# A change to a kernel

A Trainium2 kernel in raw Bass. Each change is traced through the code before it is run; then its result is given, and at the end why.

## The inputs

From the reference program:

~~~python
kernel_name = 'mk_adj_ffn_d4_adj_r2_1bdf22'
~~~

The reference program's inputs, by name, type and shape:

~~~text
x: float32 [16, 512, 128]
adj: int32 [16, 512, 512]
nodemask: float32 [16, 512]
L0_gnn_W: float32 [128, 128]
L0_gnn_a: float32 [256, 1]
L0_ffn_W_in: float32 [128, 644]
L0_ffn_conv_w: float32 [384, 4]
L0_ffn_conv_b: float32 [384]
L0_ffn_dt_bias: float32 [4]
L0_ffn_A_log: float32 [4]
L0_ffn_D: float32 [4]
L0_ffn_norm_w: float32 [256]
L0_ffn_W_out: float32 [256, 128]
L0_ffn_W_lin: float32 [128, 128]
L0_ffn_b_lin: float32 [128]
L1_gnn_W: float32 [128, 128]
L1_gnn_a: float32 [256, 1]
L1_ffn_router_w: float32 [8, 128]
L1_ffn_w1: float32 [8, 128, 128]
L1_ffn_b1: float32 [8, 128]
L1_ffn_w2: float32 [8, 128, 128]
L1_ffn_b2: float32 [8, 128]
L2_gnn_W: float32 [128, 128]
L2_gnn_a: float32 [256, 1]
L2_ffn_Wg: float32 [128, 8]
L2_ffn_bg: float32 [8]
L2_ffn_W1: float32 [8, 128, 512]
L2_ffn_b1: float32 [8, 512]
L2_ffn_W2: float32 [8, 512, 128]
L2_ffn_b2: float32 [8, 128]
L3_gnn_W: float32 [128, 128]
L3_gnn_b: float32 [128]
L3_gnn_a: float32 [4, 64]
L3_ffn_Wr: float32 [128, 8]
L3_ffn_br: float32 [8]
L3_ffn_ln_g: float32 [8, 128]
L3_ffn_ln_b: float32 [8, 128]
L3_ffn_W1: float32 [8, 128, 512]
L3_ffn_b1: float32 [8, 512]
L3_ffn_W2: float32 [8, 512, 128]
L3_ffn_b2: float32 [8, 128]
~~~

## The kernel

This version passes the check below. Parts that the changes do not touch are left out, as marked.

~~~python
import numpy as np
import concourse.bass as bass
from concourse import mybir
from contextlib import ExitStack
F32 = mybir.dt.float32
F32R = mybir.dt.float32r
BF16 = mybir.dt.bfloat16
I32 = mybir.dt.int32
U32 = mybir.dt.uint32
ALU = mybir.AluOpType
ACT = mybir.ActivationFunctionType
AX = mybir.AxisListType
B, N, D = 16, 512, 128
P = 128
R = N // P
PAIRS = B // 2
E = 8
LN_EPS = 1e-5
SLOPE = 0.2
MASKED = -float(2 ** 53)
def pairs(eng, body):
    body(0)
    with eng.Fori(1, PAIRS - 1) as pair:
        body(pair)
    body(PAIRS - 1)
def wait(eng, sem, value):
    if isinstance(value, int) and value <= 0:
        return
    eng.wait_ge(sem, value)
def layer_semaphores(nc, ctx, name):
# ... lines 31 to 34 left out
    def sem(n):
        made.append(nc.alloc_semaphore(name=f"{name}_{n}"))
        return made[-1]
    ctx.callback(clear)
    return sem
def alone(eng, passed):
    eng.sem_inc(passed, 1)
class Chain:
    def __init__(self, eng, sem, per_pair):
        self.eng, self.sem, self.per_pair = eng, sem, per_pair
        self.base, self.count, self.before = 0, 0, 0
    def pair(self, pair):
        self.base, self.count = pair * self.per_pair + self.before, 0
    def end_pair(self):
        assert self.count == self.per_pair, f"chain {self.count}"
    def link(self, ins):
        self.count += 1
        ins.then_inc(self.sem, 1)
# ... lines 53 to 61 stand in the diff
            return ctx.enter_context(nc.sbuf_tensor(f"{name}_{n}", shape, dt))
# ... lines 63 to 118 stand in the diff
            if load:
                x_in, adj, nm = load
                x_v = x_in.rearrange("b (r p) d -> p (b r) d", p=P)
                adj_v = adj.rearrange("b (r p) j -> p (b r) j", p=P)
# ... lines 123 to 129 stand in the diff
                    sp.dma_start(bias_row[:, r, :], bias.partition_broadcast(P)).then_inc(w_loaded, 16)
            if load:
                sp.dma_start(nm_sb[:, :], nm).then_inc(w_loaded, 16)
                def load_adj(pair, half):
# ... lines 134 to 147 stand in the diff
                        load_adj(pair, half)
                for half in range(2):
                    store_mask(PAIRS - 1, half)
# ... lines 151 to 198 stand in the diff
                act.wait_ge(xT_ready, 2 * pair + half + 1)
                nc.scalar.copy(xT[:, half, :], ps_xT[:, :]).then_inc(xT_copied, 1)
# ... lines 201 to 260 stand in the diff
                if load:
                    dve.wait_ge(x_loaded[0], 16)
                    if not (isinstance(pair, int) and pair == 0):
# ... lines 264 to 485 stand in the diff
    NG = E * HC
    LAG = 2
    LATE = LAG + 1
    unit = NG // 8
    S_TRANSPOSE, S_LOGITS, S_TOP, S_TANH, S_COMBINE_W, S_COMB_T, S_COMB_SPLIT = [unit * k for k in range(7)]
    S_OUT = LATE + 2
    S_UPDATE = S_OUT + 1
    S_STATS, S_NORM, S_NORM2 = unit + 1, 5 * unit, 7 * unit
    Hs = F32R if split_h else F32
    HR = 2 if split_h else 4
    ctx = ExitStack()
    with ctx:
        def sb(n, shape, dt=F32):
            return ctx.enter_context(nc.sbuf_tensor(f"{name}_{n}", shape, dt))
        def pb(n):
            return ctx.enter_context(nc.psum_tensor(f"{name}_{n}", [P, 512], F32))
        sem = layer_semaphores(nc, ctx, name)
# ... lines 503 to 511 left out
        with ExitStack() as setup:
            def ssb(n, shape, dt=F32):
                return setup.enter_context(nc.sbuf_tensor(f"{name}_{n}", shape, dt))
# ... lines 515 to 519 left out
            small_loaded, staged = sem("small_loaded"), [sem("staged0"), sem("staged1")]
            split_done, scaled, bias_mm, zeroed, w2_high = [sem(n) for n in ("w_split", "scaled", "bias_mm", "zeroed", "w2_high")]
            with nc.Block() as block:
# ... lines 523 to 528 left out
                def _(sp):
                    for dst, src in small:
                        sp.dma_start(dst, src).then_inc(small_loaded, 16)
                    for e in range(E):
                        wait(sp, split_done, 2 * e - 1)
                        sp.dma_start(stage[:, 0, :], w1[e]).then_inc(staged[0], 16)
                        wait(sp, split_done, 2 * e)
# ... lines 536 to 543 left out
                def _(dve):
# ... lines 545 to 548 left out
                    for e in range(E):
# ... lines 550 to 561 left out
                        if split_h:
                            nc.vector.tensor_copy(w2v, stage[:, 1, :]).then_inc(w2_high, 1)
                            dve.wait_ge(w2_high, e + 1)
                            nc.vector.tensor_tensor(w2l[:, e, :, :].rearrange("p c d -> p (c d)"), stage[:, 1, :],
                                                    w2v.bitcast(F32), ALU.subtract).then_inc(split_done, 1)
# ... lines 567 to 581 left out
        stats, aggr, rstd = sb("stats", [P, 2, R, 6]), sb("aggr", [P, 2, R, 2]), sb("rstd", [P, 2, R])
        xn = sb("xn", [P, 2, R, P])
        xT = sb("xT", [P, N])
# ... lines 585 to 604 left out
        ps_w, ps_xT, ps_small, ps_out = pb("ps_w"), pb("ps_xT"), pb("ps_small"), pb("ps_out")
        stats_ready, rstd_ready, xn_ready = sem("stats_ready"), sem("rstd_ready"), sem("xn_ready")
        stats2_ready, rstd2_ready, xn2_ready = sem("stats2_ready"), sem("rstd2_ready"), sem("xn2_ready")
        xT_ready, xT_copied = sem("xT_ready"), sem("xT_copied")
# ... lines 609 to 612 left out
        out_ready, x_done = sem("out_ready"), sem("x_done")
        dve_chain, pool_chain = sem("dve_chain"), sem("pool_chain")
        def steps(pair, half):
            first = isinstance(pair, int) and pair == 0 and half == 0
# ... lines 617 to 626 left out
            def rstd_of(pair, half):
                b = 2 * pair + half
                pool.wait_ge(stats_ready, b + 1)
                chain.link(nc.gpsimd.tensor_tensor(rstd[:, half, :], aggr[:, half, :, 1], env["eps"][:, :], ALU.add))
                nc.gpsimd.tensor_tensor(rstd[:, half, :], rstd[:, half, :], env["minus_half"][:, :], ALU.pow)\
                  .then_inc(rstd_ready, 1)
# ... lines 633 to 641 left out
                chain.link(nc.gpsimd.tensor_tensor(rstd2[:, :], aggr2[:, :, 1], env["eps"][:, :], ALU.add))
# ... lines 643 to 745 left out
            def normalize(pair, half):
                b = 2 * pair + half
                dve.wait_ge(rstd_ready, b + 1)
                wait(dve, xT_ready, b - 1)
                for r in range(R):
                    ins = nc.vector.tensor_scalar(xn[:, half, r, :], X[:, bass.ds(b * N + r * D, D)],
                                                  aggr[:, half, r, 0:1], rstd[:, half, r:r + 1], ALU.subtract, ALU.mult)
                ins.then_inc(xn_ready, 1)
# ... lines 754 to 979 left out
def mamba_layer(nc, env, name, w_in, conv_w, conv_b, dt_bias, a_log, d_skip, norm_w, w_out_t, w_lin, b_lin):
    X, ident = env["X"], env["ident"]
    INNER, STATE, HEADS, HEAD, TAPS = 256, 64, 4, 64, 4
# ... lines 983 to 985 left out
    PAD = 4
    RH = R * HEADS
    ctx = ExitStack()
    with ctx:
        def sb(n, shape, dt=F32):
            return ctx.enter_context(nc.sbuf_tensor(f"{name}_{n}", shape, dt))
        def pb(n):
            return ctx.enter_context(nc.psum_tensor(f"{name}_{n}", [P, 512], F32))
        sem = layer_semaphores(nc, ctx, name)
# ... lines 995 to 1010 left out
            zeros = ssb("zeros", [P, PAD])
# ... lines 1012 to 1066 left out
        stats, aggr, rstd = sb("stats", [P, 2, R, 6]), sb("aggr", [P, 2, R, 2]), sb("rstd", [P, 2, R])
        xn = sb("xn", [P, 2, R, P])
        xT = sb("xT", [P, N])
# ... lines 1070 to 1076 left out
        rest, exp_rest = sb("rest", [P, RH]), sb("exp_rest", [P, RH])
# ... lines 1078 to 1090 left out
        ps_bc, ps_c1, ps_c2, ps_s, ps_small, ps_c3 = [pb(n) for n in ("ps_bc", "ps_c1", "ps_c2", "ps_s", "ps_small", "ps_c3")]
# ... lines 1092 to 1102 left out
            def body(pair):
                for half in range(2):
                    first = isinstance(pair, int) and pair == 0 and half == 0
                    last = isinstance(pair, int) and pair == PAIRS - 1 and half == 1
                    nxt = (pair, 1) if half == 0 else (pair + 1, 0)
                    for r in range(R):
                        body_of(pair, half, r, first, last, nxt)
# ... lines 1110 to 1113 left out
            def rstd_of(pair, half):
                b = 2 * pair + half
                pool.wait_ge(stats_ready, b + 1)
                chain.link(nc.gpsimd.tensor_tensor(rstd[:, half, :], aggr[:, half, :, 1], env["eps"][:, :], ALU.add))
                nc.gpsimd.tensor_tensor(rstd[:, half, :], rstd[:, half, :], env["minus_half"][:, :], ALU.pow)\
                  .then_inc(rstd_ready, 1)
# ... lines 1120 to 1152 left out
            def body(pair):
                chain.pair(pair)
                inner(pair)
                if not (isinstance(pair, int) and pair == PAIRS - 1):
                    chain.end_pair()
# ... lines 1158 to 1160 left out
            def copy_xT(b):
                act.wait_ge(f_ready, b * FU + 1)
                wait(act, x_split, b)
                wait(act, f_ready, (b - 1) * FU + FU)
                nc.scalar.copy(xT[:, :], ps_f[0][:, :]).then_inc(f_read, 1)
# ... lines 1166 to 1401 left out
            def body(pair):
                chain.pair(pair)
                inner(pair)
                if not (isinstance(pair, int) and pair == PAIRS - 1):
                    chain.end_pair()
# ... lines 1407 to 1410 left out
        def _(pe):
# ... lines 1412 to 1506 left out
            def step(pair, half, r, first, last, nxt):
# ... lines 1508 to 1526 left out
def build(nc, a, out, layers=range(8), only_load=None):
    ctx = ExitStack()
    with ctx:
        X = ctx.enter_context(nc.sbuf_tensor("X", [P, B * N], F32))
        ident = ctx.enter_context(nc.sbuf_tensor("ident", [P, P], F32))
        minus_half = ctx.enter_context(nc.sbuf_tensor("minus_half", [P, R], F32))
        ident_zero, ident_done = (ctx.enter_context(nc.semaphore(n)) for n in ("ident_zero", "ident_done"))
        dve_passed, pool_passed = (ctx.enter_context(nc.semaphore(n)) for n in ("dve_passed", "pool_passed"))
        out_stored = ctx.enter_context(nc.semaphore("out_stored"))
        mask_dram = nc.dram_tensor("mask_dram", [B, P, R * N], BF16, kind="Internal").ap()
        eps = ctx.enter_context(nc.sbuf_tensor("eps", [P, R], F32))
        env = {"X": X, "ident": ident, "minus_half": minus_half, "eps": eps, "mask_dram": mask_dram,
               "dve_passed": dve_passed, "pool_passed": pool_passed}
        with nc.Block() as block:
            @block.gpsimd
            def _(pool):
                nc.gpsimd.memset(minus_half[:, :], -0.5)
                nc.gpsimd.memset(eps[:, :], LN_EPS)
                nc.gpsimd.memset(ident[:, :], 0.0).then_inc(ident_zero, 1)
# ... lines 1546 to 1551 left out
        else:
            gnn_layer(nc, env, "g0", a["L0_gnn_W"], a["L0_gnn_Wt"], a["L0_gnn_A"], 1, elu=True,
                      node_mask=True, load=(a["x"], a["adj"], a["nodemask"]))
# ... lines 1555 to 1574 left out
        with nc.Block() as block:
            @block.sync
            def _(sp):
                out_v = out.rearrange("b (r p) d -> p (b r) d", p=P)
                sp.dma_start(out_v, X[:, :].rearrange("p (t d) -> p t d", d=D)).then_inc(out_stored, 16)
                sp.wait_ge(out_stored, 16)
def _layout(inputs):
    arrays = {k: np.ascontiguousarray(v) for k, v in inputs.items()}
    arrays["nodemask"] = np.ascontiguousarray(inputs["nodemask"].reshape(B * R, P).T)
    for l in range(4):
        w, a = arrays.pop(f"L{l}_gnn_W"), arrays.pop(f"L{l}_gnn_a")
        if l >= 2:
            w = w.T
# ... lines 1588 to 1597 stand in the diff
    arrays["L0_ffn_conv_w"] = np.ascontiguousarray(arrays["L0_ffn_conv_w"].T)
    arrays["L0_ffn_W_out_t"] = np.ascontiguousarray(arrays.pop("L0_ffn_W_out").T)
    arrays["L1_ffn_router_w"] = np.ascontiguousarray(arrays["L1_ffn_router_w"].T)
    for l in (1, 2, 3):
        name = f"L{l}_ffn_b1"
        arrays[name] = np.ascontiguousarray(arrays[name].reshape(-1, P).T)
        arrays[f"L{l}_ffn_b2"] = np.ascontiguousarray(arrays[f"L{l}_ffn_b2"].T)
    for name in ("L3_ffn_ln_g", "L3_ffn_ln_b"):
        arrays[name] = np.ascontiguousarray(arrays[name].T)
# ... lines 1607 to 1618 left out
~~~

## The check

Each version is built for the chip and then run in the instruction-level simulator with its race detector on. The run must end, and the outputs must be finite and agree with the reference within bounds. A version can fail by a data race, a semaphore race, a deadlock, NaN or inf, wrong values, a read of memory that it has not written, or a refusal by the build. The simulator fills memory that was never written with NaN and refuses most reads of bytes that still belong to an earlier tile. The race detector takes semaphore waits and drains, with what follows from them, as order. Queue order serves between TensorE's matmuls and transposes, except in the row-tile case below; on another engine it does not order a compute instruction's write after an earlier compute instruction's read, whatever the distance. It also counts as data races, when nothing orders them, two engines on one PSUM bank and 32-partition quadrant, reads included; two matmuls from different row tiles of one tiling mode into one bank and quadrant; and two Pool instructions in which different Q7 cores both read or both write the same 16 partitions, the cores being counted from each operand's start partition. A wait on an engine's compute instruction covers its earlier compute instructions. Most reads of SBUF or PSUM bytes last written under another tensor's name are refused, padding included.

## Change 1, to the kernel above

~~~diff
--- before.py
+++ after.py
@@ -53,9 +53,15 @@
         self.eng.wait_ge(self.sem, self.base + self.count)
     def end_prologue(self):
         self.before, self.count = self.count, 0
-def gnn_layer(nc, env, name, w, wt, a_cols, heads, elu=False, node_mask=None, bias=None, load=None):
+def gnn_layer(nc, env, name, w, wt, a_pad, heads, elu=False, node_mask=None, bias=None, load=None):
     X, ident, mask_dram = env["X"], env["ident"], env["mask_dram"]
     C = D // heads
+    T = heads * R
+    Z_AT, LEAKY_AT, COPY_AT, ATTEND_AT = 5, 4, -1, -2
+    STATS_AT, NORM_AT, XT_AT, ROWS_AT, SPLIT_AT, SIDES_AT, WH_AT = 12, 11, 10, 9, 8, 7, 2
+    MASK_AT = 7
+    FINISH_AT, ELU_AT, UPDATE_AT = -(T + 2), -(T + 3), -(T + 4)
+    TAIL = T + 4
     ctx = ExitStack()
     with ctx:
         def sb(n, shape, dt=F32):
@@ -63,56 +69,70 @@
         def pb(n):
             return ctx.enter_context(nc.psum_tensor(f"{name}_{n}", [P, 512], F32))
         sem = layer_semaphores(nc, ctx, name)
-        w_sb, wt_sb, a_sb = sb("w", [P, D]), sb("wt", [P, D]), sb("a", [P, 2 * heads])
-        wa = sb("wa", [P, 2 * heads])
-        wt_bc = sb("wt_bc", [P, heads, P])
-        stats, aggr = sb("stats", [P, 2, R, 6]), sb("aggr", [P, 2, R, 2])
-        rstd = sb("rstd", [P, 2, R])
+        w_sb, wt_sb, a_sb = sb("w", [P, D]), sb("wt", [P, D]), sb("a", [P, P])
+        wa = sb("wa", [P, P])
+        st_const = sb("st_const", [P, 1])
+        row_lo, row_hi = sb("row_lo", [P, 1]), sb("row_hi", [P, 1])
+        head_lo, head_hi = sb("head_lo", [P, heads]), sb("head_hi", [P, heads])
+        stats, aggr, rstd = sb("stats", [P, 2, R, 6]), sb("aggr", [P, 2, R, 2]), sb("rstd", [P, 2, R])
         xn = sb("xn", [P, 2, R, P])
         xT = sb("xT", [P, 2, N])
         wh = sb("wh", [P, 2, R, D])
-        s_col = sb("s_col", [P, 2, R, heads])
-        tm = sb("tm", [P, 2, R, N])
-        tmax = sb("tmax", [P, 2, R])
-        z_max, top = sb("z_max", [P, R]), sb("top", [P, R])
-        c1, c2 = sb("c1", [P, 2, R]), sb("c2", [P, 2, R])
-        e1, e2 = sb("e1", [P, 2, N]), sb("e2", [P, 2, N])
-        prob = sb("prob", [P, 2, N])
-        probT = sb("probT", [P, 2, R, P])
-        rowsum = sb("rowsum", [P, 2, R, heads])
-        rinv = sb("rinv", [P, R, heads])
+        rows = sb("rows", [P, N], F32R)
+        lhs, rhs = sb("lhs", [P, 2, heads, N], F32R), sb("rhs", [P, 2, N], F32R)
+        score = sb("score", [P, 2, R, N])
+        z_max, z_low, neg_top = sb("z_max", [P, 2, R]), sb("z_low", [P, R]), sb("neg_top", [P, 2, R])
+        prob, probT = sb("prob", [P, R, N]), sb("probT", [P, R, R, P])
+        rowsum, rinv = sb("rowsum", [P, 2, R, heads]), sb("rinv", [P, R, heads])
         att = sb("att", [P, 2, N])
         neg, eneg = sb("neg", [P, N]), sb("eneg", [P, N])
+        mask = sb("mask", [P, 2, R * N], BF16)
         if bias is not None:
-            bias_col = sb("bias_col", [P, 1])
-            bias_lhs = sb("bias_lhs", [P, P])
-            bias_row = sb("bias_row", [P, R, D])
-            st_const = sb("st_const", [P, 2 * heads])
-            s_const = sb("s_const", [P, heads])
-        mask = sb("mask", [P, 2, R * N], BF16)
+            bias_col, bias_row = sb("bias_col", [P, 1]), sb("bias_row", [P, R, D])
         if load:
-            adj_in = sb("adj_in", [P, 2, R, N], I32)
-            nm_sb = sb("nm", [P, B * R])
-        ps_xT, ps_wh, ps_s, ps_out = pb("ps_xT"), pb("ps_wh"), pb("ps_s"), pb("ps_out")
-        ps_t = [pb(f"ps_t{i}") for i in range(2)]
+            adj_in, nm_sb = sb("adj_in", [P, 2, R, N], I32), sb("nm", [P, B * R])
+        ps_xT, ps_wh = pb("ps_xT"), pb("ps_wh")
+        ps_out = [pb(f"ps_out{i}") for i in range(2)]
+        ps_z = [pb(f"ps_z{i}") for i in range(2)]
         ps_pT = [pb(f"ps_pT{i}") for i in range(2)]
-        w_loaded, wa_done, wa_copied, setup_done = sem("w_loaded"), sem("wa_done"), sem("wa_copied"), sem("setup_done")
+        w_loaded, wa_done, wa_copied, consts = [sem(n) for n in ("w_loaded", "wa_done", "wa_copied", "consts")]
         stats_ready, rstd_ready, xn_ready = sem("stats_ready"), sem("rstd_ready"), sem("xn_ready")
-        xT_ready, xT_copied = sem("xT_ready"), sem("xT_copied")
-        wh_ready, wh_copied = sem("wh_ready"), sem("wh_copied")
-        t_ready, bias_ready, exps_ready = sem("t_ready"), sem("bias_ready"), sem("exps_ready")
-        prob_ready, pT_ready, pT_copied = sem("prob_ready"), sem("pT_ready"), sem("pT_copied")
-        out_done, out_used, neg_ready, eneg_ready = sem("out_done"), sem("out_used"), sem("neg_ready"), sem("eneg_ready")
-        att_ready, x_done = sem("att_ready"), sem("x_done")
+        xT_ready, xT_copied, wh_ready, wh_copied = [sem(n) for n in ("xT_ready", "xT_copied", "wh_ready", "wh_copied")]
+        rows_ready, rows_split, sides_ready = sem("rows_ready"), sem("rows_split"), sem("sides_ready")
+        z_ready, scored, leaky_done, top_ready = sem("z_ready"), sem("scored"), sem("leaky_done"), sem("top_ready")
+        prob_ready, pT_ready, pT_copied, out_done = [sem(n) for n in ("prob_ready", "pT_ready", "pT_copied", "out_done")]
+        out_used, neg_ready, eneg_ready, att_ready, x_done = [
+            sem(n) for n in ("out_used", "neg_ready", "eneg_ready", "att_ready", "x_done")]
         dve_chain, pool_chain = sem("dve_chain"), sem("pool_chain")
         if load:
-            x_loaded = [sem("x_loaded0"), sem("x_loaded1")]
-            adj_loaded = [sem("adj_loaded0"), sem("adj_loaded1")]
-            mask_done = sem("mask_done")
-            mask_stored = [sem("mask_stored0"), sem("mask_stored1")]
+            x_loaded, adj_loaded = [sem("x_loaded0"), sem("x_loaded1")], [sem("adj_loaded0"), sem("adj_loaded1")]
+            mask_done, mask_stored = sem("mask_done"), [sem("mask_stored0"), sem("mask_stored1")]
         else:
             mask_loaded = [sem("mask_loaded0"), sem("mask_loaded1")]
-            half_free = sem("half_free")
+        def tile_at(pair, half, k, ahead):
+            turn, rest = divmod(half * T + k + ahead, 2 * T)
+            if isinstance(pair, int) and not 0 <= pair + turn < PAIRS:
+                return None
+            return pair + turn, rest // T, rest % T // R, rest % R
+        def graph_at(pair, half, k, ahead):
+            t = tile_at(pair, half, k, ahead)
+            return t[:2] if t and t[2:] == (0, 0) else None
+        def tile_number(pair, half, h, r):
+            return (2 * pair + half) * T + h * R + r
+        def walk(eng, step):
+            before = -(-STATS_AT // T)
+            for k in range(-before * T, 0):
+                step(0, 0, k)
+            for k in range(2 * T):
+                step(0, k // T, k % T)
+            with eng.Fori(1, PAIRS - 2) as pair:
+                for k in range(2 * T):
+                    step(pair, k // T, k % T)
+            for pair in (PAIRS - 2, PAIRS - 1):
+                for k in range(2 * T):
+                    step(pair, k // T, k % T)
+            for k in range(TAIL - T + 1):
+                step(PAIRS, 0, k)
         block = ctx.enter_context(nc.Block())
         @block.sync
         def _(sp):
@@ -123,7 +143,7 @@
                 sp.dma_start(X[:, 0:2 * N].rearrange("p (t d) -> p t d", d=D), x_v[:, 0:2 * R, :]).then_inc(x_loaded[0], 16)
             sp.dma_start(w_sb[:, :], w).then_inc(w_loaded, 16)
             sp.dma_start(wt_sb[:, :], wt).then_inc(w_loaded, 16)
-            sp.dma_start(a_sb[:, :], a_cols).then_inc(w_loaded, 16)
+            sp.dma_start(a_sb[:, :], a_pad).then_inc(w_loaded, 16)
             if bias is not None:
                 sp.dma_start(bias_col[:, :], bias.rearrange("(p o) -> p o", o=1)).then_inc(w_loaded, 16)
                 for r in range(R):
@@ -134,14 +154,14 @@
                     wait(sp, mask_done, 2 * pair + half - 1)
                     sp.dma_start(adj_in[:, half, :, :], adj_v[:, bass.ds((2 * pair + half) * R, R), :])\
                       .then_inc(adj_loaded[half], 16)
-                load_adj(0, 0)
-                load_adj(0, 1)
-                sp.dma_start(X[:, 2 * N:B * N].rearrange("p (t d) -> p t d", d=D), x_v[:, 2 * R:, :]).then_inc(x_loaded[1], 16)
                 def store_mask(pair, half):
                     b = 2 * pair + half
                     sp.wait_ge(mask_done, b + 1)
                     sp.dma_start(mask_dram[bass.ds(b, 1)].rearrange("b p n -> p (b n)"), mask[:, half, :])\
                       .then_inc(mask_stored[half], 16)
+                load_adj(0, 0)
+                load_adj(0, 1)
+                sp.dma_start(X[:, 2 * N:B * N].rearrange("p (t d) -> p t d", d=D), x_v[:, 2 * R:, :]).then_inc(x_loaded[1], 16)
                 with sp.Fori(1, PAIRS) as pair:
                     for half in range(2):
                         store_mask(pair - 1, half)
@@ -151,48 +171,62 @@
                 for half in range(2):
                     sp.wait_ge(mask_stored[half], 16 * PAIRS)
             else:
-                with sp.Fori(0, PAIRS) as pair:
-                    for half in range(2):
-                        b = 2 * pair + half
-                        sp.wait_ge(half_free, b + 1)
-                        sp.dma_start(mask[:, half, :], mask_dram[bass.ds(b, 1)].rearrange("b p n -> p (b n)"))\
-                          .then_inc(mask_loaded[half], 16)
+                def load_mask(pair, half):
+                    wait(sp, scored, (2 * pair + half - 1) * T)
+                    sp.dma_start(mask[:, half, :], mask_dram[bass.ds(2 * pair + half, 1)].rearrange("b p n -> p (b n)"))\
+                      .then_inc(mask_loaded[half], 16)
+                load_mask(0, 0)
+                load_mask(0, 1)
+                with sp.Fori(1, PAIRS) as pair:
+                    load_mask(pair, 0)
+                    load_mask(pair, 1)
         n_loads = 16 * (3 + (1 + R if bias is not None else 0) + (1 if load else 0))
         @block.gpsimd
         def _(pool):
             def rstd_of(pair, half):
                 b = 2 * pair + half
                 pool.wait_ge(stats_ready, b + 1)
-                chain.link(nc.gpsimd.tensor_tensor(rstd[:, half, :], aggr[:, half, :, 1], env["eps"][:, :], ALU.add))
+                nc.gpsimd.tensor_tensor(rstd[:, half, :], aggr[:, half, :, 1], env["eps"][:, :], ALU.add)\
+                  .then_inc(pool_chain, 1)
+                pool.wait_ge(pool_chain, b + 1)
                 nc.gpsimd.tensor_tensor(rstd[:, half, :], rstd[:, half, :], env["minus_half"][:, :], ALU.pow)\
                   .then_inc(rstd_ready, 1)
+            def sides(pair, half):
+                b = 2 * pair + half
+                pool.wait_ge(rows_split, 3 * b + 3)
+                alone(pool, env["pool_passed"])
+                wait(pool, z_ready, (b - 1) * T)
+                alone(pool, env["pool_passed"])
+                for h in range(heads):
+                    nc.gpsimd.tensor_scalar(lhs[:, half, h, :], rows[:, :].bitcast(F32), head_lo[:, h:h + 1], head_hi[:, h:h + 1],
+                                            ALU.mult, ALU.add)
+                nc.gpsimd.tensor_scalar(rhs[:, half, :], rows[:, :].bitcast(F32), row_hi[:, :], row_lo[:, :], ALU.mult, ALU.add)\
+                    .then_inc(sides_ready, 1)
             def residual(pair, half):
                 b = 2 * pair + half
                 pool.wait_ge(att_ready, b + 1)
-                if bias is not None:
-                    chain.link(nc.gpsimd.tensor_tensor(att[:, half, :], att[:, half, :],
-                                                       bias_row[:, :, :].rearrange("p r d -> p (r d)"), ALU.add))
                 alone(pool, env["pool_passed"])
                 nc.gpsimd.tensor_tensor(X[:, bass.ts(b, N)], X[:, bass.ts(b, N)], att[:, half, :], ALU.add)\
-                  .then_inc(x_done, 1)
-            chain = Chain(pool, pool_chain, 0)
-            if bias is not None:
-                pool.wait_ge(w_loaded, n_loads)
-            rstd_of(0, 0)
-            rstd_of(0, 1)
-            chain.end_prologue()
-            chain.per_pair = 4 if bias is not None else 2
-            def body(pair):
-                last = isinstance(pair, int) and pair == PAIRS - 1
-                chain.pair(pair)
-                for half in range(2):
-                    if not last:
-                        rstd_of(pair + 1, half)
-                    if not elu:
-                        residual(pair, half)
-                if not last:
-                    chain.end_pair()
-            pairs(pool, body)
+                    .then_inc(x_done, 1)
+            nc.gpsimd.memset(row_lo[0:64, :], 1.0)
+            nc.gpsimd.memset(row_lo[64:P, :], 0.0)
+            nc.gpsimd.memset(row_hi[0:64, :], 0.0)
+            nc.gpsimd.memset(row_hi[64:P, :], 1.0)
+            nc.gpsimd.memset(head_hi[0:64, :], 0.0)
+            nc.gpsimd.memset(head_lo[64:P, :], 0.0).then_inc(consts, 1)
+            pool.wait_ge(consts, 1)
+            nc.gpsimd.tensor_tensor(head_lo[0:64, :], ident[0:64, 0:heads], ident[0:64, 32:32 + heads], ALU.add)
+            nc.gpsimd.tensor_tensor(head_hi[64:P, :], ident[64:P, 64:64 + heads], ident[64:P, 96:96 + heads], ALU.add)\
+                .then_inc(consts, 1)
+            pool.wait_ge(consts, 2)
+            def step(pair, half, k):
+                if g := graph_at(pair, half, k, STATS_AT):
+                    rstd_of(*g)
+                if g := graph_at(pair, half, k, SIDES_AT):
+                    sides(*g)
+                if not elu and (g := graph_at(pair, half, k, UPDATE_AT)):
+                    residual(*g)
+            walk(pool, step)
         @block.scalar
         def _(act):
             def copy_xT(pair, half):
@@ -201,60 +235,43 @@
             def copy_wh(pair, half):
                 b = 2 * pair + half
                 act.wait_ge(wh_ready, b + 1)
-                wait(act, bias_ready, heads * (b - 1))
-                nc.scalar.copy(wh[:, half, :, :].rearrange("p r d -> p (r d)"), ps_wh[:, :])
-                nc.scalar.copy(s_col[:, half, :, :].rearrange("p r h -> p (r h)"), ps_s[:, 0:R * heads])\
-                  .then_inc(wh_copied, 1)
-            def exps(unit, u2, r):
+                wait(act, out_done, (b - 1) * T)
+                nc.scalar.copy(wh[:, half, :, :].rearrange("p r d -> p (r d)"), ps_wh[:, :]).then_inc(wh_copied, 1)
+            def exp(pair, half, h, r):
+                n = tile_number(pair, half, h, r)
                 if r == 0:
-                    act.wait_ge(bias_ready, unit + 1)
-                wait(act, prob_ready, unit * R + r - 1)
-                nc.scalar.activation(e1[:, r % 2, :], tm[:, u2, r, :], ACT.Exp, bias=c1[:, u2, r:r + 1])
-                nc.scalar.activation(e2[:, r % 2, :], tm[:, u2, r, :], ACT.Exp, bias=c2[:, u2, r:r + 1], scale=SLOPE)\
-                  .then_inc(exps_ready, 1)
-            def copy_pT(unit, r):
-                n = unit * R + r
+                    act.wait_ge(top_ready, (2 * pair + half) * heads + h + 1)
+                wait(act, pT_ready, n - R + 1)
+                if h == 0 and r == 0:
+                    wait(act, out_used, 2 * pair + half - 1)
+                nc.scalar.activation(prob[:, r, :], score[:, (half * heads + h) % 2, r, :], ACT.Exp,
+                                     bias=neg_top[:, (half * heads + h) % 2, r:r + 1],
+                                     accum_out=rowsum[:, half, r, h:h + 1]).then_inc(prob_ready, 1)
+            def copy_pT(pair, half, h, r):
+                n = tile_number(pair, half, h, r)
                 act.wait_ge(pT_ready, n + 1)
-                wait(act, out_done, n - 1)
-                nc.scalar.copy(probT[:, r % 2, :, :].rearrange("p c i -> p (c i)"), ps_pT[r % 2][:, :])\
-                  .then_inc(pT_copied, 1)
-            def elu_exp(b):
-                act.wait_ge(neg_ready, b + 1)
+                wait(act, out_done, n - R + 1)
+                nc.scalar.copy(probT[:, r, :, :].rearrange("p c i -> p (c i)"), ps_pT[r % 2][:, :]).then_inc(pT_copied, 1)
+            def elu_exp(pair, half):
+                act.wait_ge(neg_ready, 2 * pair + half + 1)
                 nc.scalar.activation(eneg[:, :], neg[:, :], ACT.Exp).then_inc(eneg_ready, 1)
             act.wait_ge(wa_done, 1)
-            nc.scalar.copy(wa[:, :], ps_s[:, 0:2 * heads]).then_inc(wa_copied, 1)
-            copy_xT(0, 0)
-            copy_wh(0, 0)
-            def body(pair):
-                first = isinstance(pair, int) and pair == 0
-                last = isinstance(pair, int) and pair == PAIRS - 1
-                for half in range(2):
-                    b = 2 * pair + half
-                    following = (pair, 1) if half == 0 else (pair + 1, 0)
-                    for h in range(heads):
-                        unit = b * heads + h
-                        u2 = (half * heads + h) % 2
-                        ahead = h == heads - 1 and not (last and half == 1)
-                        if ahead:
-                            copy_xT(*following)
-                        exps(unit, u2, 0)
-                        exps(unit, u2, 1)
-                        if ahead:
-                            copy_wh(*following)
-                        if elu and h == 0 and not (first and half == 0):
-                            elu_exp(b - 1)
-                        copy_pT(unit, 0)
-                        exps(unit, u2, 2)
-                        copy_pT(unit, 1)
-                        exps(unit, u2, 3)
-                        copy_pT(unit, 2)
-                        copy_pT(unit, 3)
-            pairs(act, body)
-            if elu:
-                elu_exp(B - 1)
+            nc.scalar.copy(wa[:, :], ps_wh[:, 0:P]).then_inc(wa_copied, 1)
+            nc.scalar.copy(st_const[:, :], ps_wh[:, P:P + 1]).then_inc(wa_copied, 1)
+            def step(pair, half, k):
+                if g := graph_at(pair, half, k, XT_AT):
+                    copy_xT(*g)
+                if t := tile_at(pair, half, k, 0):
+                    exp(*t)
+                if g := graph_at(pair, half, k, WH_AT):
+                    copy_wh(*g)
+                if t := tile_at(pair, half, k, COPY_AT):
+                    copy_pT(*t)
+                if elu and (g := graph_at(pair, half, k, ELU_AT)):
+                    elu_exp(*g)
+            walk(act, step)
         @block.vector
         def _(dve):
-            chain = Chain(dve, dve_chain, 0)
             def graph_stats(pair, half):
                 b = 2 * pair + half
                 wait(dve, xn_ready, b - 1)
@@ -264,222 +281,184 @@
                         dve.wait_ge(x_loaded[1], 16)
                 for r in range(R):
                     ins = nc.vector.bn_stats(stats[:, half, r, :], X[:, bass.ds(b * N + r * D, D)])
-                chain.link(ins)
+                ins.then_inc(dve_chain, 1)
+                dve.wait_ge(dve_chain, b + 1)
                 alone(dve, env["dve_passed"])
                 for r in range(R):
                     ins = nc.vector.bn_aggr(aggr[:, half, r, :], stats[:, half, r, :])
                 ins.then_inc(stats_ready, 1)
+            def normalize(pair, half):
+                b = 2 * pair + half
+                dve.wait_ge(rstd_ready, b + 1)
+                wait(dve, xT_ready, b - 1)
+                for r in range(R):
+                    ins = nc.vector.tensor_scalar(xn[:, half, r, :], X[:, bass.ds(b * N + r * D, D)],
+                                                  aggr[:, half, r, 0:1], rstd[:, half, r:r + 1], ALU.subtract, ALU.mult)
+                ins.then_inc(xn_ready, 1)
             def make_mask(pair, half):
                 dve.wait_ge(adj_loaded[half], 16 * (pair + 1))
                 wait(dve, mask_stored[half], 16 * pair)
                 nc.vector.tensor_scalar(mask[:, half, :], adj_in[:, half, :, :].rearrange("p r j -> p (r j)"),
                                         0.0, MASKED, ALU.is_le, ALU.mult).then_inc(mask_done, 1)
-            def normalize(pair, half):
-                b = 2 * pair + half
-                dve.wait_ge(rstd_ready, b + 1)
-                wait(dve, xT_ready, b - 1)
-                for r in range(R):
-                    ins = nc.vector.tensor_scalar(xn[:, half, r, :], X[:, bass.ds(b * N + r * D, D)],
-                                                  aggr[:, half, r, 0:1], rstd[:, half, r:r + 1], ALU.subtract, ALU.mult)
-                ins.then_inc(xn_ready, 1)
+            def split_rows(pair, half):
+                b = 2 * pair + half
+                dve.wait_ge(rows_ready, b + 1)
+                wait(dve, sides_ready, b)
+                nc.vector.tensor_scalar(rows[:, :], ps_xT[:, :], st_const[:, :], None, ALU.add).then_inc(rows_split, 1)
+                dve.wait_ge(rows_split, 3 * b + 1)
+                for q in (32, 96):
+                    nc.vector.scalar_tensor_tensor(rows[q:q + 32, :], ps_xT[q:q + 32, :], st_const[q:q + 32, :],
+                                                   rows[q:q + 32, :].bitcast(F32), ALU.add, ALU.subtract)\
+                        .then_inc(rows_split, 1)
             def scores(pair, half, h, r):
-                b = 2 * pair + half
-                unit = b * heads + h
-                u2 = (half * heads + h) % 2
-                if r == 0:
-                    dve.wait_ge(t_ready, unit + 1)
+                n = tile_number(pair, half, h, r)
+                dve.wait_ge(z_ready, n + 1)
                 if h == 0 and r == 0:
                     if load:
-                        dve.wait_ge(mask_done, b + 1)
+                        dve.wait_ge(mask_done, 2 * pair + half + 1)
                     else:
                         dve.wait_ge(mask_loaded[half], 16 * (pair + 1))
-                if r == 0:
-                    alone(dve, env["dve_passed"])
-                ins = nc.vector.tensor_tensor_reduce(out=tm[:, u2, r, :], in0=ps_t[u2][:, :],
-                                                     in1=mask[:, half, r * N:(r + 1) * N],
-                                                     scale=1.0, scalar=-3.0e38, op0=ALU.add, op1=ALU.max,
-                                                     accum_out=tmax[:, u2, r:r + 1])
-                return ins
-            def shifts(pair, half, h, ins):
-                b = 2 * pair + half
+                wait(dve, prob_ready, n - 2 * R + 1)
+                alone(dve, env["dve_passed"])
                 u2 = (half * heads + h) % 2
-                chain.link(ins)
-                dve.wait_ge(wh_copied, b + 1)
-                s = s_col[:, half, :, h]
-                if bias is not None:
-                    chain.link(nc.vector.tensor_scalar(s, s, s_const[:, h:h + 1], None, ALU.add))
-                chain.link(nc.vector.tensor_tensor(z_max[:, :], tmax[:, u2, :], s, ALU.add))
-                chain.link(nc.vector.scalar_tensor_tensor(top[:, :], z_max[:, :], SLOPE, z_max[:, :], ALU.mult, ALU.max))
-                ins = nc.vector.tensor_tensor(c1[:, u2, :], s, top[:, :], ALU.subtract)
-                if not load and h == heads - 1:
-                    ins.then_inc(half_free, 1)
-                nc.vector.scalar_tensor_tensor(c2[:, u2, :], s, SLOPE, top[:, :], ALU.mult, ALU.subtract)\
-                  .then_inc(bias_ready, 1)
-            def probs(pair, half, h, r):
-                n = ((2 * pair + half) * heads + h) * R + r
-                dve.wait_ge(exps_ready, n + 1)
-                wait(dve, pT_ready, n - 1)
-                nc.vector.scalar_tensor_tensor(prob[:, r % 2, :], e1[:, r % 2, :], 1.0, e2[:, r % 2, :], ALU.mult, ALU.max,
-                                               accum_out=rowsum[:, half, r, h:h + 1]).then_inc(prob_ready, 1)
+                nc.vector.tensor_tensor_reduce(out=score[:, u2, r, :], in0=ps_z[r % 2][:, :],
+                                               in1=mask[:, half, r * N:(r + 1) * N],
+                                               scale=1.0, scalar=-3.0e38, op0=ALU.add, op1=ALU.max,
+                                               accum_out=z_max[:, u2, r:r + 1]).then_inc(scored, 1)
+            def leaky(pair, half, h, r):
+                n = tile_number(pair, half, h, r)
+                u2 = (half * heads + h) % 2
+                dve.wait_ge(scored, n + 1)
+                nc.vector.scalar_tensor_tensor(score[:, u2, r, :], score[:, u2, r, :], SLOPE, score[:, u2, r, :],
+                                               ALU.mult, ALU.max).then_inc(leaky_done, 1)
+            def top(pair, half, h):
+                u = (2 * pair + half) * heads + h
+                u2 = (half * heads + h) % 2
+                nc.vector.tensor_scalar(z_low[:, :], z_max[:, u2, :], -SLOPE, None, ALU.mult).then_inc(leaky_done, 1)
+                dve.wait_ge(leaky_done, (u + 1) * (R + 1))
+                nc.vector.scalar_tensor_tensor(neg_top[:, u2, :], z_max[:, u2, :], -1.0, z_low[:, :], ALU.mult, ALU.min)\
+                    .then_inc(top_ready, 1)
             def finish(pair, half):
                 b = 2 * pair + half
-                dve.wait_ge(prob_ready, (b + 1) * heads * R)
-                chain.link(nc.vector.reciprocal(rinv[:, :, :], rowsum[:, half, :, :]))
+                dve.wait_ge(prob_ready, (b + 1) * T)
+                nc.vector.reciprocal(rinv[:, :, :], rowsum[:, half, :, :]).then_inc(finish_chain, 1)
+                dve.wait_ge(finish_chain, links * b + 1)
                 if node_mask is not None:
-                    chain.link(nc.vector.tensor_tensor(rinv[:, :, 0], rinv[:, :, 0], nm_sb[:, bass.ds(b * R, R)], ALU.mult))
-                dve.wait_ge(out_done, (b + 1) * heads * R)
+                    nc.vector.tensor_tensor(rinv[:, :, 0], rinv[:, :, 0], nm_sb[:, bass.ds(b * R, R)], ALU.mult)\
+                        .then_inc(finish_chain, 1)
+                    dve.wait_ge(finish_chain, links * b + 2)
+                dve.wait_ge(out_done, (b + 1) * T)
                 if not elu:
                     wait(dve, x_done, b - 1)
-                ins = nc.vector.tensor_tensor(att[:, half, :].rearrange("p (r h c) -> p r h c", r=R, h=heads),
-                                              ps_out[:, :].rearrange("p (r h c) -> p r h c", r=R, h=heads),
-                                              rinv[:, :, :].unsqueeze(3).to_broadcast([P, R, heads, C]), ALU.mult)
+                nc.vector.tensor_tensor(att[:, half, :].rearrange("p (r h c) -> p r h c", r=R, h=heads),
+                                        ps_out[half][:, :].rearrange("p (r h c) -> p r h c", r=R, h=heads),
+                                        rinv[:, :, :].unsqueeze(3).to_broadcast([P, R, heads, C]), ALU.mult)\
+                    .then_inc(out_used, 1)
+                dve.wait_ge(out_used, b + 1)
                 if elu:
-                    ins.then_inc(out_used, 1)
-                    dve.wait_ge(out_used, b + 1)
                     wait(dve, eneg_ready, b)
                     nc.vector.tensor_scalar(neg[:, :], att[:, half, :], 0.0, None, ALU.min).then_inc(neg_ready, 1)
-                else:
-                    ins.then_inc(att_ready, 1)
-            def elu_finish(b, half):
+                elif bias is not None:
+                    nc.vector.tensor_tensor(att[:, half, :], att[:, half, :], bias_row[:, :, :].rearrange("p r d -> p (r d)"),
+                                            ALU.add).then_inc(att_ready, 1)
+            def elu_update(pair, half):
+                b = 2 * pair + half
                 dve.wait_ge(eneg_ready, b + 1)
-                chain.link(nc.vector.scalar_tensor_tensor(att[:, half, :], att[:, half, :], 0.0, eneg[:, :], ALU.max, ALU.add))
+                nc.vector.scalar_tensor_tensor(att[:, half, :], att[:, half, :], 0.0, eneg[:, :], ALU.max, ALU.add)\
+                    .then_inc(att_ready, 1)
+                dve.wait_ge(att_ready, b + 1)
                 nc.vector.scalar_tensor_tensor(X[:, bass.ts(b, N)], att[:, half, :], -1.0, X[:, bass.ts(b, N)],
                                                ALU.add, ALU.add).then_inc(x_done, 1)
-            if not load:
-                dve.sem_inc(half_free, 2)
-            graph_stats(0, 0)
-            graph_stats(0, 1)
-            normalize(0, 0)
-            if load:
-                make_mask(0, 0)
-            normalize(0, 1)
-            if load:
-                make_mask(0, 1)
+            finish_chain = sem("finish_chain")
+            links = 2 if node_mask is not None else 1
             dve.wait_ge(w_loaded, n_loads)
-            dve.wait_ge(wa_copied, 1)
-            if bias is not None:
-                nc.vector.tensor_copy(bias_lhs[:, :], bias_col[:, :].to_broadcast([P, P]))
-            nc.vector.tensor_copy(wt_bc[:, :, :], wa[:, heads:2 * heads].unsqueeze(2).to_broadcast([P, heads, P]))\
-              .then_inc(setup_done, 1)
-            if bias is not None:
-                dve.wait_ge(wa_done, 2)
-                nc.vector.tensor_copy(st_const[:, :], ps_s[:, 64:64 + 2 * heads]).then_inc(setup_done, 1)
-                dve.wait_ge(setup_done, 2)
-                chain.link(nc.vector.tensor_tensor(s_const[:, :], st_const[:, 0:heads], st_const[:, heads:], ALU.add))
-            for r in range(R):
-                ins = scores(0, 0, 0, r)
-            shifts(0, 0, 0, ins)
-            chain.end_prologue()
-            n_shift = 4 if bias is not None else 3
-            chain.per_pair = 2 + 2 * heads * n_shift + 2 * (2 if node_mask is not None else 1) + (2 if elu else 0)
-            def body(pair):
-                first = isinstance(pair, int) and pair == 0
-                last = isinstance(pair, int) and pair == PAIRS - 1
-                chain.pair(pair)
-                for half in range(2):
-                    b = 2 * pair + half
-                    for h in range(heads):
-                        if h < heads - 1:
-                            nxt = (pair, half, h + 1)
-                        else:
-                            nxt = (pair, 1, 0) if half == 0 else (pair + 1, 0, 0)
-                        ahead = not (last and half == 1 and h == heads - 1)
-                        probs(pair, half, h, 0)
-                        if h == 0 and not last:
-                            graph_stats(pair + 1, half)
-                        probs(pair, half, h, 1)
-                        if elu and h == 0 and not (first and half == 0):
-                            elu_finish(b - 1, 1 - half)
-                        if ahead:
-                            scores(*nxt, 0)
-                        probs(pair, half, h, 2)
-                        if ahead:
-                            scores(*nxt, 1)
-                        probs(pair, half, h, 3)
-                        if ahead:
-                            scores(*nxt, 2)
-                            shifts(*nxt, scores(*nxt, 3))
-                    finish(pair, half)
-                    if not last:
-                        normalize(pair + 1, half)
-                        if load:
-                            make_mask(pair + 1, half)
-                if not (first or last):
-                    chain.end_pair()
-                elif first:
-                    chain.before -= chain.per_pair - chain.count
-            pairs(dve, body)
-            if elu:
-                elu_finish(B - 1, 1)
-                dve.wait_ge(x_done, B)
-            else:
-                dve.wait_ge(x_done, B)
+            dve.wait_ge(wa_copied, 2)
+            def step(pair, half, k):
+                if g := graph_at(pair, half, k, STATS_AT):
+                    graph_stats(*g)
+                if t := tile_at(pair, half, k, Z_AT):
+                    scores(*t)
+                if g := graph_at(pair, half, k, NORM_AT):
+                    normalize(*g)
+                if load and (g := graph_at(pair, half, k, MASK_AT)):
+                    make_mask(*g)
+                if t := tile_at(pair, half, k, LEAKY_AT):
+                    leaky(*t)
+                    if t[3] == R - 1:
+                        top(*t[:3])
+                if g := graph_at(pair, half, k, SPLIT_AT):
+                    split_rows(*g)
+                if g := graph_at(pair, half, k, FINISH_AT):
+                    finish(*g)
+                if elu and (g := graph_at(pair, half, k, UPDATE_AT)):
+                    elu_update(*g)
+            walk(dve, step)
+            dve.wait_ge(x_done, B)
         @block.tensor
         def _(pe):
-            def front(pair, half):
+            def transpose_x(pair, half):
                 b = 2 * pair + half
                 pe.wait_ge(xn_ready, b + 1)
+                wait(pe, rows_split, 3 * b)
                 for r in range(R):
                     ins = nc.tensor.transpose(ps_xT[:, r * P:(r + 1) * P], xn[:, half, r, :], ident[:, :])
                 ins.then_inc(xT_ready, 1)
+            def rows_of(pair, half):
+                b = 2 * pair + half
                 pe.wait_ge(xT_copied, b + 1)
+                nc.tensor.matmul(ps_xT[:, :], wa[:, :], xT[:, half, :], start=True, stop=True).then_inc(rows_ready, 1)
+            def wh_of(pair, half):
+                b = 2 * pair + half
                 wait(pe, wh_copied, b)
                 for r in range(R):
-                    nc.tensor.matmul(ps_wh[:, r * P:(r + 1) * P], xT[:, half, r * P:(r + 1) * P], w_sb[:, :],
-                                     start=True, stop=True)
-                for r in range(R):
-                    ins = nc.tensor.matmul(ps_s[:, r * heads:(r + 1) * heads], xT[:, half, r * P:(r + 1) * P],
-                                           wa[:, 0:heads], start=True, stop=True)
+                    ins = nc.tensor.matmul(ps_wh[:, r * P:(r + 1) * P], xT[:, half, r * P:(r + 1) * P], w_sb[:, :],
+                                           start=True, stop=True)
                 ins.then_inc(wh_ready, 1)
-            def t_rows(pair, half, h):
-                unit = (2 * pair + half) * heads + h
-                wait(pe, bias_ready, unit - 1)
-                nc.tensor.matmul(ps_t[(half * heads + h) % 2][:, :], wt_bc[:, h, :], xT[:, half, :],
-                                 start=True, stop=True).then_inc(t_ready, 1)
-            def transpose_probs(unit, r):
-                n = unit * R + r
+            def z_of(pair, half, h, r):
+                n = tile_number(pair, half, h, r)
+                if h == 0 and r == 0:
+                    pe.wait_ge(sides_ready, 2 * pair + half + 1)
+                wait(pe, scored, n - 1)
+                nc.tensor.matmul(ps_z[r % 2][:, :], lhs[:, half, h, r * P:(r + 1) * P], rhs[:, half, :],
+                                 start=True, stop=True).then_inc(z_ready, 1)
+            def transpose_probs(pair, half, h, r):
+                n = tile_number(pair, half, h, r)
                 pe.wait_ge(prob_ready, n + 1)
                 wait(pe, pT_copied, n - 1)
                 for c in range(R):
-                    ins = nc.tensor.transpose(ps_pT[r % 2][:, c * P:(c + 1) * P], prob[:, r % 2, c * P:(c + 1) * P],
-                                              ident[:, :])
+                    ins = nc.tensor.transpose(ps_pT[r % 2][:, c * P:(c + 1) * P], prob[:, r, c * P:(c + 1) * P], ident[:, :])
                 ins.then_inc(pT_ready, 1)
             def attend(pair, half, h, r):
                 b = 2 * pair + half
-                n = (b * heads + h) * R + r
+                n = tile_number(pair, half, h, r)
                 if h == 0 and r == 0:
-                    wait(pe, out_used if elu else att_ready, b)
+                    wait(pe, out_used, b - 1)
+                    pe.wait_ge(wh_copied, b + 1)
                 pe.wait_ge(pT_copied, n + 1)
                 for c in range(R):
-                    ins = nc.tensor.matmul(ps_out[:, r * D + h * C:r * D + (h + 1) * C], probT[:, r % 2, c, :],
+                    ins = nc.tensor.matmul(ps_out[half][:, r * D + h * C:r * D + (h + 1) * C], probT[:, r, c, :],
                                            wh[:, half, c, h * C:(h + 1) * C], start=c == 0, stop=c == R - 1)
                 ins.then_inc(out_done, 1)
             pe.wait_ge(w_loaded, n_loads)
-            nc.tensor.matmul(ps_s[:, 0:2 * heads], wt_sb[:, :], a_sb[:, :], start=True, stop=True).then_inc(wa_done, 1)
-            pe.wait_ge(setup_done, 1)
-            if bias is not None:
-                nc.tensor.matmul(ps_s[:, 64:64 + 2 * heads], bias_lhs[:, :], a_sb[:, :], start=True, stop=True)\
-                  .then_inc(wa_done, 1)
-                pe.wait_ge(setup_done, 2)
-            front(0, 0)
-            t_rows(0, 0, 0)
-            def body(pair):
-                last = isinstance(pair, int) and pair == PAIRS - 1
-                for half in range(2):
-                    for h in range(heads):
-                        unit = (2 * pair + half) * heads + h
-                        if h < heads - 1:
-                            t_rows(pair, half, h + 1)
-                        elif not (last and half == 1):
-                            following = (pair, 1) if half == 0 else (pair + 1, 0)
-                            front(*following)
-                            t_rows(*following, 0)
-                        for r in range(R):
-                            transpose_probs(unit, r)
-                            if r >= 1:
-                                attend(pair, half, h, r - 1)
-                        attend(pair, half, h, R - 1)
-            pairs(pe, body)
+            nc.tensor.matmul(ps_wh[:, 0:P], wt_sb[:, :], a_sb[:, :], start=True, stop=True)
+            nc.tensor.matmul(ps_wh[:, P:P + 1], a_sb[:, :], bias_col[:, :] if bias is not None else a_sb[:, P - 1:P],
+                             start=True, stop=True).then_inc(wa_done, 1)
+            pe.wait_ge(wa_copied, 2)
+            pe.wait_ge(consts, 2)
+            def step(pair, half, k):
+                if t := tile_at(pair, half, k, Z_AT):
+                    z_of(*t)
+                if g := graph_at(pair, half, k, ROWS_AT):
+                    rows_of(*g)
+                if t := tile_at(pair, half, k, ATTEND_AT):
+                    attend(*t)
+                if g := graph_at(pair, half, k, XT_AT):
+                    transpose_x(*g)
+                if g := graph_at(pair, half, k, WH_AT):
+                    wh_of(*g)
+                if t := tile_at(pair, half, k, 0):
+                    transpose_probs(*t)
+            walk(pe, step)
 def moe_layer(nc, env, name, w1, b1, w2, b2, router, router_bias, hidden, keep_tokens=False, own_ln=None, split_h=True):
     X, ident = env["X"], env["ident"]
     HC = hidden // P
@@ -1588,10 +1567,10 @@
         arrays[f"L{l}_gnn_W"], arrays[f"L{l}_gnn_Wt"] = np.ascontiguousarray(w), np.ascontiguousarray(w.T)
         heads = a.shape[0] if l == 3 else 1
         a = a.reshape(heads, 2, D // heads)
-        cols = np.zeros((D, 2 * heads), a.dtype)
+        cols = np.zeros((D, P), a.dtype)
         for h in range(heads):
-            for side in range(2):
-                cols[h * (D // heads):(h + 1) * (D // heads), side * heads + h] = a[h, side]
+            for q in range(4):
+                cols[h * (D // heads):(h + 1) * (D // heads), 32 * q + h] = a[h, q // 2]
         arrays[f"L{l}_gnn_A"] = cols
     for name in ("L0_ffn_conv_b", "L0_ffn_norm_w"):
         arrays[name] = np.ascontiguousarray(arrays[name].reshape(-1, P).T)
~~~

### Trace

1. The diff, hunk by hunk.
 - Header: step offsets (`STATS_AT=12`, `XT_AT=10`, `ROWS_AT=9`, `SPLIT_AT=8`, `SIDES_AT=7`, `Z_AT=5`, `WH_AT=2`), with `T = heads*R`.
 - Buffers: `rows`, `lhs`, `rhs` in F32R; `score`, `neg_top`, four-slot `prob`/`probT`; masks `row_lo/hi`, `head_lo/hi`; padded `wa`, `a`; banks `ps_xT`, `ps_wh`, two each of `ps_out`, `ps_z`, `ps_pT`.
 - Semaphores: `consts`, `rows_ready`, `rows_split`, `sides_ready`, `z_ready`, `scored`, `leaky_done`, `top_ready`, `finish_chain`.
 - `tile_at`, `graph_at`, `walk`: one software pipeline for Pool, ScalarE, VectorE and PE.
 - Sync: `load_mask` waits on `scored`.
 - Pool: constants, `sides`, `residual` without the bias.
 - ScalarE: `exp` with `accum_out`, `copy_pT`, `copy_wh`; `copy_xT` keeps its body.
 - VectorE: `split_rows`, `scores`, `leaky`, `top`, `finish`, `elu_update`.
 - PE: `front` is split into `transpose_x`, `rows_of`, `wh_of`; adds `z_of`.
 - `_layout`: `cols` becomes [D, 128] with column `32*q + h`.

2. Space. PSUM: 1+1+2+2+2 = 8 banks, each [P,512] fp32, which is exactly 8 × 2 KiB. SBUF for one head: X 32 KiB, score 16, adj_in 16, prob and probT 8 each, mask 8, the rest about 35 KiB. With four heads `lhs` becomes 16 KiB. That is far from 208 KiB.

3. Are the scores algebraically right? `rows = wa.T @ xT` has s in rows h and 32+h, and t in rows 64+h and 96+h. `split_rows` turns rows 32.. and 96.. into the remainder. `lhs` keeps s in 0–63 and has ones at 64+h, 96+h; `rhs` has ones in 0–63 and t above. The product is s_hi+s_lo+t_hi+t_lo. Without a bias, `a_sb[:, P-1:P]` is a zero column, so `st_const` is 0. With `neg_top = min(-z, -0.2z)` the shift equals minus the leaky maximum. The values agree.

4. Constants on Pool. `head_lo[0:64]` and `head_hi[64:P]` come from `ident`, the other halves from memset. `pool.wait_ge(consts, 2)` stands before any full-partition Pool instruction, and PE also waits for it. Every byte is written before `sides` reads it.

5. `rows` reuse. `split_rows(b)` has `wait(dve, sides_ready, b)`, so Pool has finished graph b-1. `sides(b)` waits `rows_split >= 3b+3`, and three increments per graph match. `lhs[half]` reuse: `wait(pool, z_ready, (b-1)*T)` covers graph b-2.

6. `ps_z` and `score`. `z_of(n)` waits `scored >= n-1`, so tile n-2 has been read from the same bank. `scores(n)` waits `prob_ready >= n-2R+1`, which frees the score slot of two units ago, and before `top` also frees `neg_top`. `leaky_done` rises 4+1 per unit, matching `(u+1)*(R+1)`.

7. `xT` reuse is next. `xT` is [P, 2, N], so graph b overwrites graph b-2's half. The writer is ScalarE:
 `act.wait_ge(xT_ready, 2 * pair + half + 1)`
 `nc.scalar.copy(xT[:, half, :], ps_xT[:, :])`.
 Readers on PE are `rows_of(b-2)` and `wh_of(b-2)`. The only protection in `copy_xT` itself is that `xT_ready = b+1` comes from `transpose_x(b)`, and a wait on it covers earlier PE instructions. Does `transpose_x(b)` come after `wh_of(b-2)`?

8. Positions for heads = 1, T = 4 (`_layout` gives layers 0 to 2 one head; `g0` passes 1). `transpose_x(b)` runs at absolute step 4b-10. `wh_of(b-2)` runs at 4(b-2)-2 = 4b-10. They share a step. PE's `step` issues `XT_AT` first and `WH_AT` after it:
 `transpose_x(*g)` and then `wh_of(*g)`.
 So the transpose of graph b is ahead of the read of graph b-2, and its increment says nothing about that read.

9. By hand at the first trip. `walk` starts with `before = 3`, k from -12. At k = -2: `XT_AT` gives divmod(8, 8) = (1, 0), graph (1,0), b = 2. `WH_AT` gives tile 0, graph (0,0), b = 0. PE issues four transposes into `ps_xT` (`xT_ready` → 3), then four matmuls reading `xT[:, 0, ...]`, then `wh_ready` → 1. ScalarE at k = -2 issues `copy_xT(1,0)`: waits `xT_ready >= 3`, then writes `xT[:, 0, :]`. Its wait for `wh_ready >= 1` is in `copy_wh(0,0)`, later in the same step. In `Fori`, at k = 2, `XT_AT` gives tile 12, graph (pair+1, 1), and `WH_AT` gives tile 4, graph (pair, 1): the same two-graph distance. The last such meeting is b = 15 with b-2 = 13.

10. Can another chain order the pair? Before that copy ScalarE waited on `wa_done` and `xT_ready` up to 3. No exp has run yet, as the first is at k = 0. `transpose_x(2)` waits `xn_ready >= 3` and `rows_split >= 6`; both derive from normalizing and splitting graphs up to 2 and 1. `rows_split = 6` follows `rows_ready = 2`, issued by `rows_of(1)` at step 4·1-9 = -5, before `wh_of(0)` at -2. Nothing derives from `wh_ready`. The old `front` ran transpose and wh matmuls of one graph together, so this cover existed there; it has gone. The Trainium skill's "Architecture — The Big Picture" describes engines as parallel and joined only by semaphores, so ScalarE can overwrite `xT[:, 0, :]` while PE reads it.

11. T = 16 (four heads): transpose at 16b-10, `wh_of(b-2)` at 16b-34, well earlier. Only the one-head layers are hit, and `g0` is the first layer.

12. Remaining places. Deadlock in `g0`: `transpose_x(b)` at 4b-10 needs the split of b-1 at 4b-12; `sides(b)` at 4b-7 needs z tiles to step 4b-10; `finish` at 4b+6 needs attend at 4b+5; the tail reaches step TB+4 for the last update. No cycle appears. `att_ready` without elu and without bias would never rise; the calls of the later layers are left out, so that stays undecided, and it would come after `g0`.

13. Weighing: the write of `xT[:, 0, :]` by `copy_xT(1,0)` has no order against the read by `wh_of(0,0)`, from the first layer's prologue onward. The missing order is in the program on every schedule and the race detector should report it. It is met before any comparison of values. The forecast is a data race.

Verdict before the run: it fails with a data race (chance of passing: 4 in 100).

### Result

The version failed with a data race.

~~~text
RaceCondition: Single-core race (core 0)
WRITE(g0_xT) without proper synchronization with prior op READ(g0_xT) which is PE instruction #21, but this WRITE is only synchronized with PE instructions through #20.
Prior Instruction I-1324 :  PE Matmult out=[dt.float32@g0_ps_wh_set:[[512, 128], [1, 128]]] in=[dt.float32@g0_w_set:[[128, 128], [1, 128]], dt.float32@g0_xT_set:[[1024, 128], [1, 128]]] start_tensor_calc=True stop_tensor_calc=True tile_size=(128, 128) tile_position=(0, 0) 
Current Instruction I-273 : ACT TensorCopy wait:S[g0_xT_ready]>=3 out=[dt.float32@g0_xT_set:[[1024, 128], [1, 512]]] in=[dt.float32@g0_ps_xT_set:[[512, 128], [1, 512]]]  update:S[g0_xT_copied]++1
~~~

## Trying a fix

Steps 7 to 10 of the trace found this fault. PE instruction #21, the last matmul of `wh_of(0,0)`, reads `xT`; the ACT copy's wait `xT_ready>=3` vouches only through #20, the last transpose of `transpose_x(1,0)`. A repair must issue that read before the increment.

~~~diff
--- before.py
+++ after.py
@@ -453,8 +453,8 @@
                 if t := tile_at(pair, half, k, ATTEND_AT):
                     attend(*t)
+                if g := graph_at(pair, half, k, WH_AT):
+                    wh_of(*g)
                 if g := graph_at(pair, half, k, XT_AT):
                     transpose_x(*g)
-                if g := graph_at(pair, half, k, WH_AT):
-                    wh_of(*g)
                 if t := tile_at(pair, half, k, 0):
                     transpose_probs(*t)
~~~

With one head, `wh_of(b-2)` now precedes `transpose_x(b)` in their shared step 4b-10, so `xT_ready >= b+1` covers the read. The moved wait needs `copy_wh(b-3)` from step 4b-14, so no cycle arises. With four heads the calls never share a step. Counts and space stay the same. The remaining risk is a fault that the first race hid, such as `att_ready` in a later layer without elu and bias, whose call is left out. Chance of passing: 83 in 100.

The patched version deadlocked.

~~~text
DeadlockException: Deadlock detected!
simulate(): machine quiescent with 5 timeline(s) still parked — deadlock:
  The program has branches, so an instruction said to be still to come may never run.
  Core 0: PL is stuck at I-5450 (EventSemaphore, just before kernel.py:209): g1_att_ready (Sem130) is 0 and must be >= 1. Nothing found on this core adds to it under that name.
  Core 0: DVE is stuck at I-26407 (FusedRegOps, just before kernel.py:324): g1_z_ready (Sem119) is 16 and must be >= 17. PE I-6599 (Matmult, kernel.py:422) adds 1 on each pass of its loop, and PE is stuck in that loop at I-26421; 18 more instructions would add to it.
[cut]
~~~

### A second try, on top of the first

The run shows the first fault gone: `g0` is passed, and a fault that it hid appears in `g1`, the one that step 12 left undecided. Pool is parked on `g1_att_ready`, 0 where 1 is needed, and nothing adds to it. Pool waits there only in `residual`, so `g1` runs without `elu`. `finish` raises `att_ready` only under `elif bias is not None`; the old `else` raised it without a bias too. The change put `out_used` on the product into `att`. Pool therefore stops in `residual(0,0)` at step 8, before `sides(2,0)` at step 9; graph 4 gets no sides, and `z_ready` stays at 16 of 17. The printed part is cut after that. Without a bias the product is final, so `residual` needs to wait on its `out_used`; with a bias it must keep `att_ready`.

~~~diff
--- before.py
+++ after.py
@@ -205,5 +205,5 @@
             def residual(pair, half):
                 b = 2 * pair + half
-                pool.wait_ge(att_ready, b + 1)
+                pool.wait_ge(att_ready if bias is not None else out_used, b + 1)
                 alone(pool, env["pool_passed"])
                 nc.gpsimd.tensor_tensor(X[:, bass.ts(b, N)], X[:, bass.ts(b, N)], att[:, half, :], ALU.add)\
~~~

`out_used` rises once per graph with the write of `att`, so `b + 1` names the right product and Pool reads finished data. `finish(b)` still waits `x_done >= b-1` before it reuses that half. For one head the update at step 4b+8 follows the finish at 4b+6, so no cycle forms, and no count or space changes. Layers with a bias keep their wait. What remains is a hidden fault in the four-head layer or in the values. Chance of passing: 85 in 100.

The patched version passed the check.

The run confirms both hunks in the simulator; the patched version was not run on a chip. Both faults are cured. In one-head layers the next transposes give up their place ahead of `wh_of`. The second hunk ran only on top of the first. Two corrections to the first try: "the last matmul of `wh_of(0,0)`" is false; 20 PE instructions precede that call, so #21 is its first. "A repair must issue that read before the increment" is too strict: a wait in `copy_xT` for `wh_ready` to reach b-1 would also order the overwrite after the read (not run).

## Why change 1 failed

The deciding rule, from the check, is that a wait on an engine's compute instruction covers that instruction and its earlier compute instructions, never later ones. The old `front` issued a graph's wh matmuls before the next graph's transposes, so the same ScalarE wait was enough there. With `wh_of` first this holds again, since the Trainium skill's "TensorE: Matmul & The Clock Gate" says matmuls complete in program order.

The second fault has another rule: a wait can end only if some instruction on that layer's path raises its semaphore. Before the change, `finish` raised `att_ready` in the `else` branch, with or without a bias. `out_used` is raised on every path, and without `elu` and bias it marks the finished `att`.

On a chip the engines meet only through semaphores, so the overwrite is a real, timing-dependent hazard (not run).

The trace in hindsight. The forecast was right, and by the real cause. Steps 8 to 10 decided it and hold.

Step 12 left open whether a later layer runs without elu and bias, where `att_ready` would never rise, because the later layers' calls are left out. The first try settled that: with the race gone, `g1` deadlocked on this semaphore. The failing version carried both faults, and the race in `g0` stopped the run first. Step 12's other finding, that `g0` has no cycle, agrees with the patched version, which ran to its end and passed.

To carry over. When a routine is split into pipeline stages at different offsets, work out for each head count where every compute reader of a reused buffer falls in its engine's order, and check that some wait or explicit drain ahead of the overwrite, directly or through a chain of waits, covers that reader, as a wait for the reader itself or for a later compute instruction of the same engine does. When an increment moves into a branch, check that every combination of options that waits for it still raises it.
